# Feed-forward bias, mean-correction and gate-bias terms moved to 32-row matmuls that open four accumulation banks at a time, with their operands replicated over the four partition groups

A Trainium2 kernel in raw Bass for eight cores, reviewed for correctness before it was run.

## The reference

~~~python
import numpy as np
import jax
import jax.numpy as jnp
def _softmax(x, axis=-1):
    return jax.nn.softmax(x, axis=axis)
def _gelu(x):
    return jax.nn.gelu(x, approximate=True)
def _silu(x):
    return jax.nn.silu(x)
def _sigmoid(x):
    return jax.nn.sigmoid(x)
def _layernorm(x, axis=-1, eps=1e-5):
    m = jnp.mean(x, axis=axis, keepdims=True)
    v = jnp.var(x, axis=axis, keepdims=True)
    return (x - m) / jnp.sqrt(v + eps)
def _scatter_add(tgt, idx, src, axis=0):
    return tgt.at[idx].add(src)
def _segment_sum(src, seg, n):
    return jax.ops.segment_sum(src, seg, n)
kernel_name = 'mk_seq_preln_d1_jaxref_1024_4457af'
def setup_inputs(seed: int = 0):
    np.random.seed(seed)
    _w = jnp.asarray
    def _L0_attn_setup():
        import jax, jax.numpy as jnp
        import numpy as np
        from jax import lax
        DIM = 1024
        B, N = (4, 4096)
        def _rmsnorm(x, gamma):
            scale = jnp.asarray(x.shape[-1], x.dtype) ** 0.5
            norm = jnp.sqrt(jnp.sum(x * x, axis=-1, keepdims=True))
            return x / jnp.maximum(norm, 1e-12) * scale * gamma
        key = jax.random.key(seed)
        k1, k2 = jax.random.split(key)
        x = jax.random.normal(k1, (B, N, DIM), dtype=jnp.float32)
        w_qkva = jax.random.normal(k2, (3 * DIM, DIM), dtype=jnp.float32) * DIM ** (-0.5)
        gamma = jnp.ones((DIM,), dtype=jnp.float32)
        return {'x': x, 'w_qkva': w_qkva, 'gamma': gamma}
    _L0_attn_in = _L0_attn_setup()
    def _L0_ffn_setup():
        import jax, jax.numpy as jnp
        import numpy as np
        B, S, D, E, H = (4, 4096, 1024, 8, 128)
        key = jax.random.key(seed)
        ks = jax.random.split(key, 7)
        s_in = 1.0 / np.sqrt(D)
        s_h = 1.0 / np.sqrt(H)
        return {'x': jax.random.normal(ks[0], (B, S, D), dtype=jnp.float32), 'W1': jax.random.normal(ks[1], (E, D, H), dtype=jnp.float32) * s_in, 'b1': jax.random.normal(ks[2], (E, H), dtype=jnp.float32) * s_in, 'W2': jax.random.normal(ks[3], (E, H, D), dtype=jnp.float32) * s_h, 'b2': jax.random.normal(ks[4], (E, D), dtype=jnp.float32) * s_h, 'Wg': jax.random.normal(ks[5], (D, E), dtype=jnp.float32) * s_in, 'bg': jax.random.normal(ks[6], (E,), dtype=jnp.float32) * s_in}
    _L0_ffn_in = _L0_ffn_setup()
    _d = {
        "L0_attn_x": _L0_attn_in["x"],
        "L0_attn_w_qkva": _L0_attn_in["w_qkva"],
        "L0_attn_gamma": _L0_attn_in["gamma"],
        "L0_ffn_W1": _L0_ffn_in["W1"],
        "L0_ffn_b1": _L0_ffn_in["b1"],
        "L0_ffn_W2": _L0_ffn_in["W2"],
        "L0_ffn_b2": _L0_ffn_in["b2"],
        "L0_ffn_Wg": _L0_ffn_in["Wg"],
        "L0_ffn_bg": _L0_ffn_in["bg"],
    }
    _x0 = _d["L0_attn_x"]
    _d["L0_attn_x"] = jax.random.normal(jax.random.fold_in(jax.random.key(seed), 1), (8, 2048, 1024), dtype=_x0.dtype)
    del _x0
    return _d
def reference(L0_attn_x, L0_attn_w_qkva, L0_attn_gamma, L0_ffn_W1, L0_ffn_b1, L0_ffn_W2, L0_ffn_b2, L0_ffn_Wg, L0_ffn_bg):
    def _L0_attn_ref(x, w_qkva, gamma):
        import jax, jax.numpy as jnp
        import numpy as np
        from jax import lax
        DIM = 1024
        B, N = (4, 4096)
        def _rmsnorm(x, gamma):
            scale = jnp.asarray(x.shape[-1], x.dtype) ** 0.5
            norm = jnp.sqrt(jnp.sum(x * x, axis=-1, keepdims=True))
            return x / jnp.maximum(norm, 1e-12) * scale * gamma
        h = _rmsnorm(x, gamma)
        qkva = jnp.einsum('bnd,ed->bne', h, w_qkva)
        q, kv, a = jnp.split(qkva, 3, axis=-1)
        a = jax.nn.sigmoid(a)
        def binary_operator(e_i, e_j):
            a_i, kv_i = e_i
            a_j, kv_j = e_j
            return (a_j * a_i, a_j * kv_i + kv_j)
        _, y = lax.associative_scan(binary_operator, (a, kv), axis=1)
        return q * y
    def _L0_ffn_ref(x, W1, b1, W2, b2, Wg, bg):
        import jax, jax.numpy as jnp
        import numpy as np
        B, S, D, E, H = (4, 4096, 1024, 8, 128)
        gate = jax.nn.softmax(jnp.einsum('bsd,de->bse', x, Wg) + bg, axis=-1)
        h = jax.nn.relu(jnp.einsum('bsd,edh->bseh', x, W1) + b1)
        y = jnp.einsum('bseh,eho->bseo', h, W2) + b2
        out = jnp.einsum('bse,bseo->bso', gate, y)
        return out
    x = L0_attn_x
    x = x + _L0_attn_ref(_layernorm(x, axis=-1), L0_attn_w_qkva, L0_attn_gamma)
    x = x + _L0_ffn_ref(_layernorm(x, axis=-1), L0_ffn_W1, L0_ffn_b1, L0_ffn_W2, L0_ffn_b2, L0_ffn_Wg, L0_ffn_bg)
    return x
~~~

## The kernel before

This version passed the check below.

~~~python
import contextlib
import numpy as np
import concourse.bass as bass
import concourse.mybir as mybir
from concourse.bass_utils import run_bass_kernel_spmd
F32 = mybir.dt.float32
BF16 = mybir.dt.bfloat16
I32 = mybir.dt.int32
ALU = mybir.AluOpType
AF = mybir.ActivationFunctionType
AX = mybir.AxisListType
D = 1024
KC = 8
E = 8
H = 128
T = 2048
TC = 512
NCH = T // TC
NT = TC // 128
class Lane:
    def __init__(self, sem):
        self.sem = sem
        self.n = 0
        self.q = []
        self.met = {}
    def _waits(self, after):
        out = []
        for tok in after:
            if tok is None:
                continue
            sem, val = tok
            if self.met.get(sem, 0) < val:
                self.met[sem] = val
                out.append((sem, val))
        return out
    def do(self, fn, *after, tick=True):
        waits = self._waits(after)
        if tick:
            self.n += 1
        sem = self.sem
        def run(eng):
            for s, v in waits:
                eng.wait_ge(s, v)
            ins = fn(eng)
            if tick:
                ins.then_inc(sem, 1)
        self.q.append(run)
        return (sem, self.n)
    def dma(self, fn, chan, *after):
        waits = self._waits(after)
        chan.n += 16
        sem = chan.sem
        def run(eng):
            for s, v in waits:
                eng.wait_ge(s, v)
            fn(eng).then_inc(sem, 16)
        self.q.append(run)
        return (sem, chan.n)
    def wait(self, *after):
        waits = self._waits(after)
        def run(eng):
            for s, v in waits:
                eng.wait_ge(s, v)
        self.q.append(run)
class Chan:
    def __init__(self, sem):
        self.sem = sem
        self.n = 0
def build_program():
    nc = bass.Bass("TRN2", target_bir_lowering=False)
    din = lambda n, s: nc.dram_tensor(n, s, F32, kind="ExternalInput").ap()
    xd = din("xd", [NCH, 128, KC * TC])
    xt = din("xt", [NCH, 128, NT * D])
    wqd = din("wqd", [KC, 128, 3 * KC * 128])
    w1d = din("w1d", [128, E * KC * 128])
    w2d = din("w2d", [128, KC * E * 128])
    wgd = din("wgd", [128, KC * 16])
    b2d = din("b2d", [E, D])
    gamd = din("gamd", [128, KC])
    b1d = din("b1d", [32, E * H])
    nmd = din("nmd", [128, 1])
    bgd = din("bgd", [128, E])
    idd = din("idd", [128, 128])
    outd = nc.dram_tensor("outd", [NCH, 128, KC * TC], F32, kind="ExternalOutput").ap()
    gscr = nc.dram_tensor("gscr", [NCH, E, TC], BF16, kind="Internal").ap()
    stack = contextlib.ExitStack()
    with stack:
        sb = lambda n, s, dt: stack.enter_context(nc.sbuf_tensor(n, s, dt))
        wq = sb("wq", [128, KC, 3, KC, 128], BF16)
        w1 = sb("w1", [128, E, KC, 128], BF16)
        w2 = sb("w2", [128, KC, E, 128], BF16)
        wgx = sb("wgx", [128, KC, 32], BF16)
        w1b = sb("w1b", [128, E, 128], BF16)
        b2p = sb("b2p", [128, D], BF16)
        sele = sb("sele", [128, 32], BF16)
        selw = sb("selw", [128, 128], BF16)
        ones = sb("ones", [128, 128], BF16)
        ident = sb("ident", [128, 128], F32)
        identb = sb("identb", [128, 128], BF16)
        gam = sb("gam", [128, KC], F32)
        wgf = sb("wgf", [128, KC, 16], F32)
        nm = sb("nm", [128, 1], F32)
        bgr = sb("bgr", [128, E], F32)
        wgs = sb("wgs", [128, E], F32)
        xb = [sb(f"xb{i}", [128, KC, TC], F32) for i in range(2)]
        xtok = sb("xtok", [128, NT, D], F32)
        xn = sb("xn", [128, NT, D], BF16)
        pb = [sb(f"pb{i}", [128, KC, TC], BF16) for i in range(3)]
        h1g = sb("h1g", [128, E, TC], BF16)
        grep = sb("grep", [128, E, TC], BF16)
        NSQ = 4
        sqr = [sb(f"sqr{i}", [128, TC], BF16) for i in range(NSQ)]
        asig = [sb(f"asig{i}", [128, TC], F32) for i in range(2)]
        NSC = 4
        sc = [sb(f"sc{i}", [128, TC], F32) for i in range(NSC)]
        rowsb = sb("rowsb", [128, TC], F32)
        gro = [sb(f"gro{i}", [128, TC], BF16) for i in range(2)]
        carry = sb("carry", [128, KC], F32)
        tm = sb("tm", [128, NT, 128], F32)
        tmi = sb("tmi", [128, NT, 10], F32)
        s8 = sb("s8", [128, NT, E], F32)
        u8 = sb("u8", [128, NT, E], F32)
        hi2 = sb("hi2", [128, NT, 2], BF16)
        vv = sb("vv", [128, NT], F32)
        sd1 = sb("sd1", [128, NT], F32)
        aa = sb("aa", [128, NT], F32)
        bb = sb("bb", [128, NT], F32)
        rr = sb("rr", [128, NT], F32)
        r2 = sb("r2", [128, NT], F32)
        va = sb("va", [128, NT], F32)
        r1 = sb("r1", [128, NT], F32)
        nb1 = sb("nb1", [128, NT], F32)
        warm = sb("warm", [128, 2], F32)
        bst = sb("bst", [128, NT, 2, 6], F32)
        mv = sb("mv", [128, NT, 2], F32)
        tok_of = [xtok, w2[:].rearrange("p a b c -> p (a b c)").bitcast(F32).rearrange("p (i d) -> p i d", d=D),
                  xtok, xtok]
        h_of = [pb[0], pb[1], pb[1], pb[1]]
        xbf_of = [pb[2], pb[0], pb[2], pb[0]]
        ps = [stack.enter_context(nc.psum_tensor(f"ps{i}", [128, TC], F32)) for i in range(8)]
        NRING = 5
        psT = ps[7]
        psR = [ps[5], ps[6]]
        sem = lambda n: stack.enter_context(nc.semaphore(n))
        PE, ACT, DVE, POOL, SP = [Lane(sem(f"s_{n}")) for n in ("pe", "act", "dve", "pool", "sp")]
        chan = lambda n: Chan(sem(n))
        ms = {}
        ms["warm"] = DVE.do(lambda e: e.memset(warm[:], 1.0))
        ms["ones"] = POOL.do(lambda e: e.memset(ones[:], 1.0 / D))
        ms["se0"] = POOL.do(lambda e: e.memset(sele[:], 0.0))
        ms["sele"] = POOL.do(lambda e: e.memset(sele[:, 9:10], 1.0 / D), ms["se0"])
        ms["sw0"] = POOL.do(lambda e: e.memset(selw[:], 0.0))
        ms["selw"] = POOL.do(lambda e: e.memset(selw[:, 16:19], -1.0), ms["sw0"])
        ms["b2"] = POOL.do(lambda e: e.memset(b2p[:], 0.0))
        ms["tm"] = POOL.do(lambda e: e.memset(tm[:], 0.0))
        b1f = h1g[:].rearrange("p a b -> p (a b)").bitcast(F32)[:, 0:E * H]
        b1h = h1g[:, 4:6, :].rearrange("p a b -> p (a b)")
        ms["b1"] = POOL.do(lambda e: e.memset(b1f, 0.0))
        ms["wgx"] = POOL.do(lambda e: e.memset(wgx[:], 0.0))
        ms["junk"] = DVE.do(lambda e: e.memset(grep[:, 0, :], 0.0))
        id_t = SP.dma(lambda e: e.dma_start(out=ident[:], in_=idd), chan("d_id"))
        xt_ch = [chan(f"d_xt{i}") for i in range(NT)]
        xt_t = {0: []}
        for i in range(NT):
            xt_t[0].append(SP.dma(lambda e, i=i: e.dma_start(
                out=xtok[:, i, :], in_=xt[0, :, i * D:(i + 1) * D]), xt_ch[i]))
        gam_t = SP.dma(lambda e: e.dma_start(out=gam[:], in_=gamd), chan("d_gam"))
        wgf_t = SP.dma(lambda e: e.dma_start(out=wgf[:].rearrange("p a b -> p (a b)"), in_=wgd), chan("d_wg"))
        bg_t = SP.dma(lambda e: e.dma_start(out=bgr[:], in_=bgd), chan("d_bg"))
        nm_t = SP.dma(lambda e: e.dma_start(out=nm[:], in_=nmd), chan("d_nm"))
        b1_t = SP.dma(lambda e: e.dma_start(out=b1f[0:32, :], in_=b1d), chan("d_b1"), ms["b1"])
        ring = {"i": 0}
        ring_free = [None] * NRING
        sc_i = {"i": 0}
        sc_free = [None] * NSC
        as_free = [None] * 2
        sq_i = {"i": 0}
        sq_free = [None] * NSQ
        psR_free = [None, None]
        gro_free = [[], []]
        xn_free = [None] * NT
        st = {"psT": None, "rowsb": None, "tm": ms["tm"], "grep": None, "h1g": None, "carry": [None] * KC}
        C = [dict(x2=[None] * KC, xbf=[None] * KC, h=[None] * KC, bn=[None] * NT, xn=[None] * NT,
                  h1g=[None] * E) for _ in range(NCH)]
        x_t = {c: [None] * KC for c in range(NCH)}
        def load_xd(c, q, *after, lane=None):
            t = (lane or SP).dma(lambda e: e.dma_start(out=xb[c % 2][:, 2 * q:2 * q + 2, :],
                                             in_=xd[c, :, q * 1024:(q + 1) * 1024]), chan(f"d_xd{c}{q}"), *after)
            x_t[c][2 * q] = t
            x_t[c][2 * q + 1] = t
        def load_xt(c, i, *after, lane=None):
            xt_t.setdefault(c, [None] * NT)[i] = (lane or SP).dma(lambda e: e.dma_start(
                out=tok_of[c][:, i, :], in_=xt[c, :, i * D:(i + 1) * D]),
                xt_ch[i] if lane is None else chan(f"d_xtp{i}"), *after)
        def ring_take():
            b = ring["i"] % NRING
            ring["i"] += 1
            return b
        def sc_take():
            b = sc_i["i"] % NSC
            sc_i["i"] += 1
            return b
        def newton(v, v_tok, out_ap, *out_after):
            t = DVE.do(lambda e: e.tensor_scalar(rr[:].bitcast(I32), v[:].bitcast(I32), 1, None,
                                                 ALU.arith_shift_right), v_tok)
            t = DVE.do(lambda e: e.tensor_scalar(rr[:].bitcast(I32), rr[:].bitcast(I32), -1.0, 1597463007.0,
                                                 ALU.mult, ALU.add), t)
            for it in range(3):
                t = DVE.do(lambda e: e.tensor_tensor(aa[:], rr[:], rr[:], ALU.mult), t)
                t = DVE.do(lambda e: e.scalar_tensor_tensor(bb[:], aa[:], -0.5, v[:], ALU.mult, ALU.mult), t)
                if it < 2:
                    t = DVE.do(lambda e: e.scalar_tensor_tensor(rr[:], bb[:], 1.5, rr[:], ALU.add, ALU.mult), t)
                else:
                    t = DVE.do(lambda e: e.scalar_tensor_tensor(out_ap, bb[:], 1.5, rr[:], ALU.add, ALU.mult),
                               t, *out_after)
                if it == 0:
                    yield t
            yield t
        def ln1_bn(c, i, halves=(0, 1)):
            for h in halves:
                t = DVE.do(lambda e, h=h: e.bn_stats(
                    bst[:, i, h, :], tok_of[c][:, i, h * TC:(h + 1) * TC]), xt_t[c][i])
            if 1 in halves:
                C[c]["bn"][i] = DVE.do(lambda e: e.bn_aggr(mv[:, i, :], bst[:, i, :, :].rearrange("p a b -> p (a b)")), t)
        def ln1_small(c):
            t = DVE.do(lambda e: e.tensor_scalar_max(va[:], mv[:, :, 1], 9.765625e-33), C[c]["bn"][NT - 1])
            for t in newton(va, t, r1[:], C[c - 1]["xn"][NT - 1]):
                yield
            C[c]["r1"] = DVE.do(lambda e: e.scalar_tensor_tensor(nb1[:], mv[:, :, 0], -1.0, r1[:],
                                                                 ALU.mult, ALU.mult), t)
            yield
        def ln1_norm(c, i):
            C[c]["xn"][i] = ACT.do(lambda e: e.activation(xn[:, i, :], tok_of[c][:, i, :], AF.Identity,
                                                          bias=nb1[:, i:i + 1], scale=r1[:, i:i + 1]),
                                   C[c]["r1"], xn_free[i])
        def ln1_turn(c, kp):
            b = ring_take()
            pbf = ps[b][:].bitcast(BF16)
            dst = h_of[c]
            for k in (2 * kp, 2 * kp + 1):
                for i in range(NT):
                    off = (k % 2) * TC + i * 128
                    t = PE.do(lambda e, k=k, i=i, off=off: e.matmul(
                        pbf[:, off:off + 128], xn[:, i, k * 128:(k + 1) * 128], identb[:],
                        start=True, stop=True, is_transpose=True),
                        C[c]["xn"][i], ms["identb"], ring_free[b] if (k % 2 == 0 and i == 0) else None,
                        tick=(k % 2 == 1 and i == NT - 1))
            for k in (2 * kp, 2 * kp + 1):
                ev = ACT.do(lambda e, k=k: e.activation(dst[:, k, :], pbf[:, (k % 2) * TC:(k % 2 + 1) * TC], AF.Copy,
                                                        scale=gam[:, k:k + 1]), t, gam_t,
                            C[c - 1].get("pe_q") if c >= 2 else None)
                C[c]["h"][k] = ev
            ring_free[b] = ev
            if kp == 3:
                for i in range(NT):
                    xn_free[i] = t
        def ln1_turn_dma(c, i):
            t = SP.dma(lambda e: e.dma_start(out=h_of[c][:, :, i * 128:(i + 1) * 128], in_=xn[:, i, :],
                                             transpose=True),
                       turn_ch[i], C[c]["xn"][i], C[c - 1]["pe_q"])
            xn_free[i] = t
            C[c].setdefault("turned", []).append(t)
        def ln1_gamma(c, k):
            C[c]["h"][k] = DVE.do(lambda e: e.tensor_scalar_mul(h_of[c][:, k, :], h_of[c][:, k, :], gam[:, k:k + 1]),
                                  gam_t, *C[c]["turned"])
        def ln2_small(psT_tok):
            bc = lambda ap: ap.unsqueeze(2).broadcast_to([128, NT, E])
            t0 = DVE.do(lambda e: e.tensor_reduce(
                tmi[:], psT[:].rearrange("p (t g m) -> p t m g", g=4, m=32)[:, :, 0:10, :], AX.X, ALU.add), psT_tok)
            st["psT"] = t0
            t = DVE.do(lambda e: e.tensor_tensor(aa[:], tmi[:, :, 8], tmi[:, :, 8], ALU.mult), t0)
            t = DVE.do(lambda e: e.tensor_tensor(vv[:], tmi[:, :, 9], aa[:], ALU.subtract), t)
            t = DVE.do(lambda e: e.tensor_scalar(vv[:], vv[:], 0.0, 1e-5, ALU.max, ALU.add), t)
            u = DVE.do(lambda e: e.tensor_tensor(u8[:], wgs[:].unsqueeze(1).broadcast_to([128, NT, E]),
                                                 tmi[:, :, 8:9].broadcast_to([128, NT, E]), ALU.mult), wgs_tok)
            u = DVE.do(lambda e: e.tensor_tensor(s8[:], tmi[:, :, 0:8], u8[:], ALU.subtract), u)
            yield
            for r in newton(vv, t, r2[:]):
                yield
            t = DVE.do(lambda e: e.tensor_tensor(s8[:], s8[:], bc(r2[:]), ALU.mult), r, u)
            t = DVE.do(lambda e: e.tensor_tensor(s8[:], s8[:], bgr[:].unsqueeze(1).broadcast_to([128, NT, E]),
                                                 ALU.add), t, bg_t)
            t2 = DVE.do(lambda e: e.tensor_reduce(aa[:], s8[:], AX.X, ALU.max), t)
            t = DVE.do(lambda e: e.tensor_tensor(s8[:], s8[:], bc(aa[:]), ALU.subtract), t2)
            yield
            ex = ACT.do(lambda e: e.activation(u8[:], s8[:], AF.Exp), t)
            s = DVE.do(lambda e: e.tensor_tensor(vv[:], vv[:], r2[:], ALU.mult), r)
            h = DVE.do(lambda e: e.tensor_copy(hi2[:, :, 0], tmi[:, :, 8]))
            h2 = DVE.do(lambda e: e.tensor_copy(hi2[:, :, 1], vv[:]), s)
            for col, src in ((16, 0), (18, 0), (19, 1), (21, 1)):
                DVE.do(lambda e, col=col, src=src: e.tensor_copy(tm[:, :, col], hi2[:, :, src]), h2, st["tm"])
            DVE.do(lambda e: e.tensor_tensor(tm[:, :, 17], tmi[:, :, 8], hi2[:, :, 0], ALU.subtract), h2)
            DVE.do(lambda e: e.tensor_tensor(tm[:, :, 20], vv[:], hi2[:, :, 1], ALU.subtract), h2)
            yield
            s = DVE.do(lambda e: e.tensor_reduce(aa[:], u8[:], AX.X, ALU.add), ex)
            s = DVE.do(lambda e: e.reciprocal(bb[:], aa[:]), s)
            s = DVE.do(lambda e: e.tensor_tensor(tm[:, :, 0:8], u8[:], bc(bb[:]), ALU.mult), s, st["tm"])
            st["sm"] = DVE.do(lambda e: e.tensor_tensor(tm[:, :, 8:16], tm[:, :, 0:8], bc(r2[:]), ALU.mult), s)
            yield
        def cs_step(c, k):
            b = sq_i["i"] % NSQ
            sq_i["i"] += 1
            prior = {0: None, 1: C[0].get("pe_q"), 2: C[0].get("pe_h1"), 3: C[1].get("pe_h1")}[c]
            src = xb[c % 2][:, k, :]
            t1 = ACT.do(lambda e: e.activation(xbf_of[c][:, k, :], src, AF.Copy), C[c]["x2"][k], prior)
            t2 = ACT.do(lambda e: e.activation(sqr[b][:], src, AF.Square), C[c]["x2"][k], sq_free[b])
            C[c]["xbf"][k] = t1
            C[c].setdefault("cs", {})[k] = (b, t1, t2)
        def rows_step(c, k):
            bank = c % 2
            for kk in range(k - 3, k + 1):
                n = 2 * (kk % 2)
                b, t1, t2 = C[c]["cs"][kk]
                for w, src, tok in ((wgx[:, kk, :], xbf_of[c][:, kk, :], t1), (sele[:], sqr[b][:], t2)):
                    t = PE.do(lambda e, n=n, kk=kk, w=w, src=src: e.matmul(
                        psR[bank][32 * n:32 * n + 32, :], w, src, start=(kk < 2), stop=(kk > KC - 3)),
                        tok, psR_free[bank] if k == 3 else None, wg_t, ms["sele"])
                    n += 1
                sq_free[b] = t
            C[c]["rows"] = t
        def rows_out(c):
            t = ACT.do(lambda e: e.activation(rowsb[:], psR[c % 2][:], AF.Copy), C[c]["rows"], st["rowsb"])
            psR_free[c % 2] = t
            C[c]["rowsb"] = t
        def fwd_transposes(c):
            for i in range(NT):
                t = PE.do(lambda e, i=i: e.matmul(psT[:, i * 128:(i + 1) * 128], rowsb[:, i * 128:(i + 1) * 128],
                                                  ident[:], start=True, stop=True, is_transpose=True),
                          C[c]["rowsb"], st["psT"], id_t, tick=(i == NT - 1))
            st["rowsb"] = t
            C[c]["fwd"] = t
        turn_ch = [chan(f"d_turn{i}") for i in range(NT)]
        bounce_ch = {n: chan(f"d_b{n}") for n in ("go", "gi")}
        def back(c):
            for i in range(NT):
                t = PE.do(lambda e, i=i: e.matmul(psT[:, i * 128:(i + 1) * 128], tm[:, i, :],
                                                  ident[:], start=True, stop=True, is_transpose=True),
                          st["psT"], st["sm"], id_t, tick=(i == NT - 1))
            st["tm"] = t
            gb = gro[c % 2]
            ta = ACT.do(lambda e: e.activation(gb[:], psT[:], AF.Copy), t, *gro_free[c % 2])
            st["psT"] = ta
            C[c]["gro"] = ta
            go = SP.dma(lambda e: e.dma_start(out=gscr[c], in_=gb[E:2 * E, :]), bounce_ch["go"], ta)
            C[c]["gi"] = SP.dma(lambda e: e.dma_start(out=grep[:], in_=gscr[c].partition_broadcast(128)),
                                bounce_ch["gi"], go, st["grep"])
            gro_free[c % 2] = [go]
        wt = ACT.do(lambda e: e.activation(warm[:, 1:2], warm[:, 0:1], AF.Sqrt), ms["warm"])
        ms["identb"] = ACT.do(lambda e: e.activation(identb[:], ident[:], AF.Copy), id_t)
        turn_bank = [psT, psR[0], psR[1], ps[4]]
        def idle_mm(n):
            for _ in range(n):
                PE.do(lambda e: e.matmul(ps[3][:], grep[:, 0, 0:128], grep[:, 0, :], start=True, stop=True),
                      ms["junk"], tick=False)
        def quick_sd(c, lo, hi):
            t = DVE.do(lambda e: e.tensor_scalar_max(va[:, lo:hi], mv[:, lo:hi, 1], 9.765625e-33),
                       C[c]["bn"][hi - 1], C[0]["sd"] if c else None)
            return t
        def quick_sqrt(c, lo, hi, t):
            C[c]["sd"] = ACT.do(lambda e: e.activation(sd1[:, lo:hi], va[:, lo:hi], AF.Sqrt), t, wt)
        def quick_r(c, lo, hi):
            t = DVE.do(lambda e: e.reciprocal(r1[:, lo:hi], sd1[:, lo:hi]), C[c]["sd"],
                       C[c - 1]["xn"][NT - 1] if c else None)
            C[c]["r1"] = DVE.do(lambda e: e.scalar_tensor_tensor(nb1[:, lo:hi], mv[:, lo:hi, 0], -1.0, r1[:, lo:hi],
                                                                 ALU.mult, ALU.mult), t)
        def head_stats(i, halves=(0, 1)):
            ln1_bn(0, i, halves)
            if 1 in halves:
                quick_sqrt(0, i, i + 1, quick_sd(0, i, i + 1))
        def head_norm(i):
            quick_r(0, i, i + 1)
            ln1_norm(0, i)
        def head_turn(i):
            for k in (0, 2, 1, 3, 4, 6, 5, 7):
                off = (k % 4 // 2) * TC + i * 128
                t = PE.do(lambda e, k=k, off=off: e.matmul(
                    turn_bank[k // 4 * 2 + k % 2][:].bitcast(BF16)[:, off:off + 128], xn[:, i, k * 128:(k + 1) * 128],
                    identb[:], start=True, stop=True, is_transpose=True),
                    C[0]["xn"][i], ms["identb"], tick=(i == NT - 1 or k == KC - 1))
                if i == NT - 1:
                    C[0].setdefault("turn", {})[k] = t
            xn_free[i] = t
        idle_mm(32)
        head_stats(0)
        head_stats(1, (0,))
        head_norm(0)
        head_turn(0)
        idle_mm(3)
        head_stats(1, (1,))
        head_stats(2, (0,))
        head_norm(1)
        head_turn(1)
        idle_mm(3)
        head_stats(2, (1,))
        head_stats(3, (0,))
        head_norm(2)
        head_turn(2)
        idle_mm(3)
        head_stats(3, (1,))
        head_norm(3)
        head_turn(3)
        for k in range(KC):
            off = (k % 4 // 2) * TC
            src = turn_bank[k // 4 * 2 + k % 2][:].bitcast(BF16)[:, off:off + TC]
            if k % 2 == 0:
                C[0]["h"][k] = DVE.do(lambda e, k=k, src=src: e.tensor_scalar_mul(h_of[0][:, k, :], src, gam[:, k:k + 1]),
                                      C[0]["turn"][k | 2], gam_t)
            else:
                C[0]["h"][k] = ACT.do(lambda e, k=k, src=src: e.activation(h_of[0][:, k, :], src, AF.Copy,
                                                                           scale=gam[:, k:k + 1]),
                                      C[0]["turn"][k | 2], gam_t)
        ACT.do(lambda e: e.activation(warm[:, 1:2], warm[:, 0:1], AF.Sigmoid))
        st["psT"], psR_free[0], psR_free[1], ring_free[4] = [C[0]["h"][k] for k in (2, 3, 6, 7)]
        POOL.wait(xt_t[0][1])
        wq_t = [None] * KC
        def load_wq(j):
            if j == 0:
                wq_t[j] = [POOL.dma(lambda e, i=i: e.dma_start(
                    out=wq[:, 0, i], in_=wqd[0, :, i * 1024:(i + 1) * 1024]), chan(f"d_wq0{i}")) for i in range(3)]
            else:
                wq_t[j] = [POOL.dma(lambda e: e.dma_start(out=wq[:, j], in_=wqd[j]), chan(f"d_wq{j}"))] * 3
        for j in range(5):
            load_wq(j)
        wg_t = POOL.do(lambda e: e.tensor_copy(wgx[:, :, 0:16], wgf[:]), wgf_t, ms["wgx"])
        load_xt(1, 0, lane=POOL)
        load_xt(1, 1, lane=POOL)
        load_wq(5)
        load_xt(1, 2, lane=POOL)
        load_xt(1, 3, lane=POOL)
        load_wq(6)
        load_wq(7)
        load_xd(1, 0, lane=POOL)
        load_xd(1, 1, lane=POOL)
        w1_t, w2_t = [], []
        def load_w1(h):
            w1_t.append(POOL.dma(lambda e: e.dma_start(
                out=w1[:, 4 * h:4 * h + 4], in_=w1d[:, h * 4096:(h + 1) * 4096]), chan(f"d_w1{h}")))
        def load_w2():
            for h in range(2):
                w2_t.append(POOL.dma(lambda e, h=h: e.dma_start(
                    out=w2[:, 4 * h:4 * h + 4], in_=w2d[:, h * 4096:(h + 1) * 4096]), chan(f"d_w2{h}"),
                    C[1]["xn"][NT - 1]))
        load_w1(0)
        load_xd(1, 2, lane=POOL)
        load_w1(1)
        load_xd(1, 3, lane=POOL)
        b2_t = POOL.dma(lambda e: e.dma_start(out=b2p[0:E, :], in_=b2d), chan("d_b2"), ms["b2"])
        wgs_tok = None
        def gate_sums():
            for k in range(KC):
                t = PE.do(lambda e, k=k: e.matmul(psT[:, 0:E], ones[:], wgx[:, k, 0:E], start=(k == 0),
                                                  stop=(k == KC - 1)), wg_t, ms["ones"], st["psT"], tick=(k == KC - 1))
            t = DVE.do(lambda e: e.tensor_scalar_mul(wgs[:], psT[:, 0:E], float(D)), t)
            st["psT"] = t
            return t
        w1b_tok = [None, None]
        def w1_sums(h):
            b = ring_take()
            for k in range(KC):
                t = PE.do(lambda e, k=k: e.matmul(ps[b][:], selw[:], w1[:, 4 * h:4 * h + 4, k, :], start=(k == 0),
                                                  stop=(k == KC - 1)),
                          w1_t[h], ms["selw"], ring_free[b] if k == 0 else None, tick=(k == KC - 1))
            sl = slice(h * 512, (h + 1) * 512)
            t = DVE.do(lambda e: e.tensor_tensor(b1f[:, sl], ps[b][:], b1f[:, sl], ALU.add), t, b1_t)
            ring_free[b] = t
            t = DVE.do(lambda e: e.tensor_copy(b1h[:, sl], b1f[:, sl]), t)
            w1b_tok[h] = DVE.do(lambda e: e.scalar_tensor_tensor(
                w1b[:, 4 * h:4 * h + 4, :].rearrange("p a b -> p (a b)"), b1h[:, sl], nm[:, 0:1], b1f[:, sl],
                ALU.mult, ALU.add), t, nm_t)
            st["h1g"] = w1b_tok[h]
        def phase_a(c, hooks):
            h = C[c]["h"]
            hbc = h_of[c]
            xc = xb[c % 2]
            def hook(key):
                for fn in hooks.get(key, []):
                    fn()
            def group(j):
                banks = [ring_take() for _ in range(3)]
                ba, bk, bq = banks
                mm = [None] * 3
                def proj(i):
                    for k in range(KC):
                        mm[i] = PE.do(lambda e, k=k: e.matmul(
                            ps[banks[i]][:], wq[:, j, i, k, :], hbc[:, k, :], start=(k == 0),
                            stop=(k == KC - 1)), h[k] if j == 0 else None, wq_t[j][i],
                            ring_free[banks[i]] if k == 0 else None, tick=(k == KC - 1))
                proj(0)
                asl = j % 2
                sg = ACT.do(lambda e: e.activation(asig[asl][:], ps[ba][:], AF.Sigmoid), mm[0], as_free[asl])
                ring_free[ba] = sg
                hook((j, 0))
                proj(1)
                s = sc_take()
                init = 0.0 if c == 0 else carry[:, j:j + 1]
                sn = DVE.do(lambda e: e.tensor_tensor_scan(sc[s][:], asig[asl][:], ps[bk][:], init,
                                                           ALU.mult, ALU.add),
                            sg, mm[1], sc_free[s], st["carry"][j])
                as_free[asl] = sn
                ring_free[bk] = sn
                cy = DVE.do(lambda e: e.tensor_copy(carry[:, j:j + 1], sc[s][:, TC - 1:TC]), sn)
                st["carry"][j] = cy
                hook((j, 1))
                proj(2)
                at = DVE.do(lambda e: e.tensor_tensor(sc[s][:], ps[bq][:], sc[s][:], ALU.mult), mm[2], cy)
                ring_free[bq] = at
                if c == 0:
                    bx = ring_take()
                    for i in range(NT):
                        tx = PE.do(lambda e, i=i: e.matmul(
                            ps[bx][:, i * 128:(i + 1) * 128], xtok[:, i, j * 128:(j + 1) * 128], ident[:],
                            start=True, stop=True, is_transpose=True),
                            xt_t[0][i], id_t, ring_free[bx] if i == 0 else None, tick=(i == NT - 1))
                    x2 = DVE.do(lambda e: e.tensor_tensor(xc[:, j, :], ps[bx][:], sc[s][:], ALU.add), tx, at)
                    ring_free[bx] = x2
                    C[0]["tx"] = tx
                else:
                    x2 = POOL.do(lambda e: e.tensor_tensor(xc[:, j, :], xc[:, j, :], sc[s][:], ALU.add),
                                 at, x_t[c][j])
                sc_free[s] = x2
                C[c]["x2"][j] = x2
                if j == KC - 1:
                    C[c]["pe_q"] = mm[2]
                hook((j, 2))
            for j in range(KC):
                group(j)
        def phase_f(c, hooks):
            def hook(key):
                for fn in hooks.get(key, []):
                    fn()
            xc = xb[c % 2]
            gb = gro[c % 2]
            def expert(e_):
                b = ring_take()
                for k in range(KC):
                    PE.do(lambda e, k=k: e.matmul(ps[b][:], w1[:, e_, k, :], xbf_of[c][:, k, :],
                                                  start=(k == 0), stop=False),
                          C[c]["xbf"][k] if e_ == 0 else None, w1_t[e_ // 4],
                          ring_free[b] if k == 0 else None, tick=False)
                t = PE.do(lambda e: e.matmul(ps[b][:], w1b[:, e_, :], gb[:], start=False, stop=True),
                          C[c]["gro"], w1b_tok[e_ // 4])
                mt = DVE.do(lambda e: e.scalar_tensor_tensor(h1g[:, e_, :], ps[b][:], 0.0, grep[:, e_, :],
                                                             ALU.max, ALU.mult), t, C[c]["gi"], st["h1g"])
                ring_free[b] = mt
                C[c]["h1g"][e_] = mt
                C[c]["pe_h1"] = t
                if e_ == E - 1:
                    st["grep"] = mt
                hook(("h", e_))
            sts = [chan(f"d_st{c}{q}") for q in range(4)]
            step = 2 if c < NCH - 1 else 1
            C[c]["st"] = {}
            def outtile(d):
                b = ring_take()
                PE.do(lambda e: e.matmul(ps[b][:], b2p[:, d * 128:(d + 1) * 128], gb[:], start=True, stop=False),
                      C[c]["gro"], b2_t, ring_free[b], tick=False)
                for e_ in range(E):
                    t = PE.do(lambda e, e_=e_: e.matmul(ps[b][:], w2[:, d, e_, :], h1g[:, e_, :],
                                                        start=False, stop=(e_ == E - 1)),
                              C[c]["h1g"][e_], w2_t[d // 4], tick=(e_ == E - 1))
                o = DVE.do(lambda e: e.tensor_tensor(xc[:, d, :], ps[b][:], xc[:, d, :], ALU.add), t,
                           C[c]["cs"][d][1], C[c]["cs"][d][2])
                ring_free[b] = o
                if d % step == step - 1:
                    lo = d - step + 1
                    C[c]["st"][d // 2] = SP.dma(lambda e: e.dma_start(
                        out=outd[c, :, lo * TC:(d + 1) * TC], in_=xc[:, lo:d + 1, :]), sts[d // 2], o)
                if d == KC - 1:
                    st["h1g"] = t
                    gro_free[c % 2].append(t)
                if d % 2 == 1 and d > 2 and c + 2 < NCH:
                    load_xd(c + 2, d // 2 - 1, C[c]["st"][d // 2 - 1])
                hook(("y", d))
            for e_ in range(E):
                expert(e_)
            for d in range(KC):
                outtile(d)
            if c + 2 < NCH:
                load_xd(c + 2, 3, C[c]["st"][3])
        def add(hooks, key, fn):
            hooks.setdefault(key, []).append(fn)
        def slices(hooks, gen_fn, keys):
            box = {}
            def first():
                box["g"] = gen_fn()
                next(box["g"])
            add(hooks, keys[0], first)
            for key in keys[1:]:
                add(hooks, key, lambda: next(box["g"], None))
            add(hooks, keys[-1], lambda: [None for _ in box["g"]])
        def stat_hooks(hooks, c):
            for k in range(KC - 1):
                add(hooks, (k + 1, 2), lambda k=k: cs_step(c, k))
                if k == 3:
                    add(hooks, (k + 2, 0), lambda k=k: rows_step(c, k))
        def ln2_hooks(hooks, c, p):
            add(hooks, p[0], lambda: cs_step(c, KC - 1))
            add(hooks, p[1], lambda: rows_step(c, KC - 1))
            add(hooks, p[1], lambda: rows_out(c))
            add(hooks, p[2], lambda: fwd_transposes(c))
            slices(hooks, lambda: ln2_small(C[c]["fwd"]), p[3:9])
            add(hooks, p[9], lambda: back(c))
        A_PLACES = [(0, 2), (1, 0), (1, 2), (1, 2), (2, 2), (3, 2), (4, 0), (4, 2), (5, 0), (5, 2)]
        F_PLACES = [("h", 0), ("h", 1), ("h", 2), ("h", 2), ("h", 3), ("h", 4), ("h", 6), ("h", 7), ("y", 0), ("y", 1)]
        hk = {}
        stat_hooks(hk, 0)
        gate = {}
        quick = {}
        for lo, j in ((0, 4), (2, 5)):
            add(hk, (j, 2), lambda lo=lo: (ln1_bn(1, lo), ln1_bn(1, lo + 1), quick.update({lo: quick_sd(1, lo, lo + 2)})))
            add(hk, (j + 1, 0), lambda lo=lo: (quick_sqrt(1, lo, lo + 2, quick[lo]), quick_r(1, lo, lo + 2)))
            add(hk, (j + 1, 1), lambda lo=lo: (ln1_norm(1, lo), ln1_norm(1, lo + 1)))
        add(hk, (5, 0), lambda: gate.update(t=gate_sums()))
        for kp, p in enumerate([(6, 2), (6, 2), (7, 0), (7, 1)]):
            add(hk, p, lambda kp=kp: ln1_turn(1, kp))
        phase_a(0, hk)
        wgs_tok = gate["t"]
        load_w2()
        for i in range(NT):
            load_xt(2, i, C[0]["tx"])
        hk = {}
        ln2_hooks(hk, 0, A_PLACES)
        stat_hooks(hk, 1)
        add(hk, (6, 2), lambda: w1_sums(0))
        add(hk, (7, 2), lambda: w1_sums(1))
        phase_a(1, hk)
        def norm_hooks(hooks, c):
            for n in range(NT):
                add(hooks, ("h", n), lambda n=n: ln1_bn(c, n))
            slices(hooks, lambda: ln1_small(c), [("h", 4), ("h", 5), ("h", 6)])
            for n in range(NT):
                add(hooks, ("h", 7) if n < 2 else ("y", 0), lambda n=n: ln1_norm(c, n))
            for n in range(NT):
                add(hooks, ("y", 1), lambda n=n: ln1_turn_dma(c, n))
            for k in range(KC):
                add(hooks, ("y", 5 + k // 4), lambda k=k: ln1_gamma(c, k))
        hk = {}
        norm_hooks(hk, 2)
        phase_f(0, hk)
        for i in range(NT):
            load_xt(3, i, C[2]["xn"][i])
        hk = {}
        ln2_hooks(hk, 1, A_PLACES)
        stat_hooks(hk, 2)
        phase_a(2, hk)
        hk = {}
        norm_hooks(hk, 3)
        phase_f(1, hk)
        hk = {}
        ln2_hooks(hk, 2, A_PLACES)
        stat_hooks(hk, 3)
        phase_a(3, hk)
        hk = {}
        ln2_hooks(hk, 3, F_PLACES)
        phase_f(2, hk)
        phase_f(3, {})
        SP.wait(*[t for c in range(NCH) for t in C[c]["st"].values()])
        block = stack.enter_context(nc.Block())
        def put(lane):
            def body(eng):
                for fn in lane.q:
                    fn(eng)
            return body
        block.sync(put(SP))
        block.gpsimd(put(POOL))
        block.scalar(put(ACT))
        block.vector(put(DVE))
        block.tensor(put(PE))
    return nc
_NC = {}
def _get_nc():
    if "nc" not in _NC:
        _NC["nc"] = build_program()
    return _NC["nc"]
def kernel(L0_attn_x, L0_attn_w_qkva, L0_attn_gamma, L0_ffn_W1, L0_ffn_b1,
           L0_ffn_W2, L0_ffn_b2, L0_ffn_Wg, L0_ffn_bg):
    x = np.asarray(L0_attn_x, dtype=np.float32)
    nb = x.shape[0]
    wq = np.asarray(L0_attn_w_qkva, dtype=np.float32)
    wqr = wq.reshape(3, KC, 128, KC, 128)[[2, 1, 0]].transpose(1, 4, 0, 3, 2)
    w1 = np.asarray(L0_ffn_W1, dtype=np.float32).reshape(E, KC, 128, H).transpose(2, 0, 1, 3)
    w2 = np.asarray(L0_ffn_W2, dtype=np.float32).reshape(E, H, KC, 128).transpose(1, 2, 0, 3)
    wg = np.zeros((128, KC, 16), dtype=np.float32)
    wg[:, :, 0:E] = np.asarray(L0_ffn_Wg, dtype=np.float32).reshape(KC, 128, E).transpose(1, 0, 2)
    wg[:, :, E] = 1.0 / D
    b1r = np.zeros((32, E * H), dtype=np.float32)
    b1r[19:22] = np.asarray(L0_ffn_b1, dtype=np.float32).reshape(1, E * H)
    nmd = np.zeros((128, 1), dtype=np.float32)
    nmd[18] = -1.0
    nmd[21] = -1.0
    shared = {
        "wqd": np.ascontiguousarray(wqr).reshape(KC, 128, 3 * KC * 128),
        "w1d": np.ascontiguousarray(w1).reshape(128, E * KC * 128),
        "w2d": np.ascontiguousarray(w2).reshape(128, KC * E * 128),
        "wgd": wg.reshape(128, KC * 16),
        "b2d": np.ascontiguousarray(np.asarray(L0_ffn_b2, dtype=np.float32)),
        "gamd": np.ascontiguousarray(np.asarray(L0_attn_gamma, dtype=np.float32).reshape(KC, 128).T),
        "b1d": b1r,
        "nmd": nmd,
        "bgd": np.ascontiguousarray(np.broadcast_to(np.asarray(L0_ffn_bg, dtype=np.float32), (128, E))),
        "idd": np.eye(128, dtype=np.float32),
    }
    in_maps = []
    for b in range(nb):
        m = dict(shared)
        xc = x[b].reshape(NCH, TC, KC, 128)
        m["xd"] = np.ascontiguousarray(xc.transpose(0, 3, 2, 1)).reshape(NCH, 128, KC * TC)
        xq = x[b].reshape(NCH, NT, 128, D)
        m["xt"] = np.ascontiguousarray(xq.transpose(0, 2, 1, 3)).reshape(NCH, 128, NT * D)
        in_maps.append(m)
    res = run_bass_kernel_spmd(_get_nc(), in_maps, core_ids=list(range(nb)))
    out = np.empty((nb, T, D), dtype=np.float32)
    for b in range(nb):
        o = res.results[b]["outd"].reshape(NCH, 128, KC, TC)
        out[b] = o.transpose(0, 3, 2, 1).reshape(T, D)
    return out
~~~

## The change

Each expert tile and each output tile needs one extra matmul for its small correction terms, and only about 22 of that matmul's 128 contraction rows carry data. The change copies those rows into all four 32-partition groups of `gb`, `w1b` and `b2p`. `open_quad` then issues four K=32 matmuls, one per row group and each into its own PSUM bank, so that the array can run them side by side. They open the accumulation with `start=True`, and the K=128 matmuls of each tile accumulate on top and close it.

~~~diff
--- before.py
+++ after.py
@@ -76,9 +76,9 @@
     w2d = din("w2d", [128, KC * E * 128])
     wgd = din("wgd", [128, KC * 16])
     b2d = din("b2d", [E, D])
     gamd = din("gamd", [128, KC])
-    b1d = din("b1d", [32, E * H])
+    b1d = din("b1d", [8, E * H])
     nmd = din("nmd", [128, 1])
     bgd = din("bgd", [128, E])
     idd = din("idd", [128, 128])
     outd = nc.dram_tensor("outd", [NCH, 128, KC * TC], F32, kind="ExternalOutput").ap()
@@ -149,9 +149,10 @@
         ms["ones"] = POOL.do(lambda e: e.memset(ones[:], 1.0 / D))
         ms["se0"] = POOL.do(lambda e: e.memset(sele[:], 0.0))
         ms["sele"] = POOL.do(lambda e: e.memset(sele[:, 9:10], 1.0 / D), ms["se0"])
         ms["sw0"] = POOL.do(lambda e: e.memset(selw[:], 0.0))
-        ms["selw"] = POOL.do(lambda e: e.memset(selw[:, 16:19], -1.0), ms["sw0"])
+        ms["selw"] = POOL.do(lambda e: e.memset(
+            selw[:].rearrange("p (r m) -> p r m", m=32)[:, :, 16:19], -1.0), ms["sw0"])
         ms["b2"] = POOL.do(lambda e: e.memset(b2p[:], 0.0))
         ms["tm"] = POOL.do(lambda e: e.memset(tm[:], 0.0))
         b1f = h1g[:].rearrange("p a b -> p (a b)").bitcast(F32)[:, 0:E * H]
         b1h = h1g[:, 4:6, :].rearrange("p a b -> p (a b)")
@@ -167,9 +168,11 @@
         gam_t = SP.dma(lambda e: e.dma_start(out=gam[:], in_=gamd), chan("d_gam"))
         wgf_t = SP.dma(lambda e: e.dma_start(out=wgf[:].rearrange("p a b -> p (a b)"), in_=wgd), chan("d_wg"))
         bg_t = SP.dma(lambda e: e.dma_start(out=bgr[:], in_=bgd), chan("d_bg"))
         nm_t = SP.dma(lambda e: e.dma_start(out=nm[:], in_=nmd), chan("d_nm"))
-        b1_t = SP.dma(lambda e: e.dma_start(out=b1f[0:32, :], in_=b1d), chan("d_b1"), ms["b1"])
+        b1_ch = chan("d_b1")
+        for r in range(4):
+            b1_t = SP.dma(lambda e, r=r: e.dma_start(out=b1f[32 * r + 16:32 * r + 24, :], in_=b1d), b1_ch, ms["b1"])
         ring = {"i": 0}
         ring_free = [None] * NRING
         sc_i = {"i": 0}
         sc_free = [None] * NSC
@@ -263,8 +266,11 @@
         def ln1_gamma(c, k):
             C[c]["h"][k] = DVE.do(lambda e: e.tensor_scalar_mul(h_of[c][:, k, :], h_of[c][:, k, :], gam[:, k:k + 1]),
                                   gam_t, *C[c]["turned"])
         def ln2_small(psT_tok):
+            tmv = tm[:].rearrange("p t (r m) -> p t r m", m=32)
+            r4 = lambda ap: ap.unsqueeze(2).broadcast_to([128, NT, 4])
+            r48 = lambda ap: ap.unsqueeze(2).broadcast_to([128, NT, 4, E])
             bc = lambda ap: ap.unsqueeze(2).broadcast_to([128, NT, E])
             t0 = DVE.do(lambda e: e.tensor_reduce(
                 tmi[:], psT[:].rearrange("p (t g m) -> p t m g", g=4, m=32)[:, :, 0:10, :], AX.X, ALU.add), psT_tok)
             st["psT"] = t0
@@ -287,16 +293,20 @@
             s = DVE.do(lambda e: e.tensor_tensor(vv[:], vv[:], r2[:], ALU.mult), r)
             h = DVE.do(lambda e: e.tensor_copy(hi2[:, :, 0], tmi[:, :, 8]))
             h2 = DVE.do(lambda e: e.tensor_copy(hi2[:, :, 1], vv[:]), s)
             for col, src in ((16, 0), (18, 0), (19, 1), (21, 1)):
-                DVE.do(lambda e, col=col, src=src: e.tensor_copy(tm[:, :, col], hi2[:, :, src]), h2, st["tm"])
-            DVE.do(lambda e: e.tensor_tensor(tm[:, :, 17], tmi[:, :, 8], hi2[:, :, 0], ALU.subtract), h2)
-            DVE.do(lambda e: e.tensor_tensor(tm[:, :, 20], vv[:], hi2[:, :, 1], ALU.subtract), h2)
+                DVE.do(lambda e, col=col, src=src: e.tensor_copy(tmv[:, :, :, col], r4(hi2[:, :, src])),
+                       h2, st["tm"])
+            DVE.do(lambda e: e.tensor_tensor(tmv[:, :, :, 17], r4(tmi[:, :, 8]), r4(hi2[:, :, 0]), ALU.subtract), h2)
+            DVE.do(lambda e: e.tensor_tensor(tmv[:, :, :, 20], r4(vv[:]), r4(hi2[:, :, 1]), ALU.subtract), h2)
             yield
             s = DVE.do(lambda e: e.tensor_reduce(aa[:], u8[:], AX.X, ALU.add), ex)
             s = DVE.do(lambda e: e.reciprocal(bb[:], aa[:]), s)
-            s = DVE.do(lambda e: e.tensor_tensor(tm[:, :, 0:8], u8[:], bc(bb[:]), ALU.mult), s, st["tm"])
-            st["sm"] = DVE.do(lambda e: e.tensor_tensor(tm[:, :, 8:16], tm[:, :, 0:8], bc(r2[:]), ALU.mult), s)
+            s = DVE.do(lambda e: e.tensor_tensor(u8[:], u8[:], bc(bb[:]), ALU.mult), s)
+            DVE.do(lambda e: e.tensor_copy(tmv[:, :, :, 0:8], r48(u8[:])), s, st["tm"])
+            st["sm"] = DVE.do(lambda e: e.tensor_tensor(
+                tmv[:, :, :, 8:16], r48(u8[:]), r2[:].unsqueeze(2).unsqueeze(3).broadcast_to([128, NT, 4, E]),
+                ALU.mult), s)
             yield
         def cs_step(c, k):
             b = sq_i["i"] % NSQ
             sq_i["i"] += 1
@@ -443,9 +453,11 @@
         load_w1(0)
         load_xd(1, 2, lane=POOL)
         load_w1(1)
         load_xd(1, 3, lane=POOL)
-        b2_t = POOL.dma(lambda e: e.dma_start(out=b2p[0:E, :], in_=b2d), chan("d_b2"), ms["b2"])
+        b2_ch = chan("d_b2")
+        for r in range(4):
+            b2_t = POOL.dma(lambda e, r=r: e.dma_start(out=b2p[32 * r:32 * r + E, :], in_=b2d), b2_ch, ms["b2"])
         wgs_tok = None
         def gate_sums():
             for k in range(KC):
                 t = PE.do(lambda e, k=k: e.matmul(psT[:, 0:E], ones[:], wgx[:, k, 0:E], start=(k == 0),
@@ -529,17 +541,21 @@
                 for fn in hooks.get(key, []):
                     fn()
             xc = xb[c % 2]
             gb = gro[c % 2]
-            def expert(e_):
-                b = ring_take()
+            def open_quad(w, n, *after):
+                banks = [ring_take() for _ in range(4)]
+                free = [ring_free[b] for b in banks]
+                for r in range(4):
+                    PE.do(lambda e, r=r: e.matmul(ps[banks[r]][:], w(n + r)[32 * r:32 * r + 32, :],
+                                                  gb[32 * r:32 * r + 32, :], start=True, stop=False),
+                          C[c]["gro"], *free, *after, tick=False)
+                return banks
+            def expert(e_, b):
                 for k in range(KC):
-                    PE.do(lambda e, k=k: e.matmul(ps[b][:], w1[:, e_, k, :], xbf_of[c][:, k, :],
-                                                  start=(k == 0), stop=False),
-                          C[c]["xbf"][k] if e_ == 0 else None, w1_t[e_ // 4],
-                          ring_free[b] if k == 0 else None, tick=False)
-                t = PE.do(lambda e: e.matmul(ps[b][:], w1b[:, e_, :], gb[:], start=False, stop=True),
-                          C[c]["gro"], w1b_tok[e_ // 4])
+                    t = PE.do(lambda e, k=k: e.matmul(ps[b][:], w1[:, e_, k, :], xbf_of[c][:, k, :],
+                                                      start=False, stop=(k == KC - 1)),
+                              C[c]["xbf"][k] if e_ == 0 else None, w1_t[e_ // 4], tick=(k == KC - 1))
                 mt = DVE.do(lambda e: e.scalar_tensor_tensor(h1g[:, e_, :], ps[b][:], 0.0, grep[:, e_, :],
                                                              ALU.max, ALU.mult), t, C[c]["gi"], st["h1g"])
                 ring_free[b] = mt
                 C[c]["h1g"][e_] = mt
@@ -549,12 +565,9 @@
                 hook(("h", e_))
             sts = [chan(f"d_st{c}{q}") for q in range(4)]
             step = 2 if c < NCH - 1 else 1
             C[c]["st"] = {}
-            def outtile(d):
-                b = ring_take()
-                PE.do(lambda e: e.matmul(ps[b][:], b2p[:, d * 128:(d + 1) * 128], gb[:], start=True, stop=False),
-                      C[c]["gro"], b2_t, ring_free[b], tick=False)
+            def outtile(d, b):
                 for e_ in range(E):
                     t = PE.do(lambda e, e_=e_: e.matmul(ps[b][:], w2[:, d, e_, :], h1g[:, e_, :],
                                                         start=False, stop=(e_ == E - 1)),
                               C[c]["h1g"][e_], w2_t[d // 4], tick=(e_ == E - 1))
@@ -570,12 +583,16 @@
                     gro_free[c % 2].append(t)
                 if d % 2 == 1 and d > 2 and c + 2 < NCH:
                     load_xd(c + 2, d // 2 - 1, C[c]["st"][d // 2 - 1])
                 hook(("y", d))
-            for e_ in range(E):
-                expert(e_)
-            for d in range(KC):
-                outtile(d)
+            for q in (0, 4):
+                banks = open_quad(lambda n: w1b[:, n, :], q, w1b_tok[q // 4])
+                for i in range(4):
+                    expert(q + i, banks[i])
+            for q in (0, 4):
+                banks = open_quad(lambda n: b2p[:, n * 128:(n + 1) * 128], q, b2_t)
+                for i in range(4):
+                    outtile(q + i, banks[i])
             if c + 2 < NCH:
                 load_xd(c + 2, 3, C[c]["st"][3])
         def add(hooks, key, fn):
             hooks.setdefault(key, []).append(fn)
@@ -682,13 +699,14 @@
     w2 = np.asarray(L0_ffn_W2, dtype=np.float32).reshape(E, H, KC, 128).transpose(1, 2, 0, 3)
     wg = np.zeros((128, KC, 16), dtype=np.float32)
     wg[:, :, 0:E] = np.asarray(L0_ffn_Wg, dtype=np.float32).reshape(KC, 128, E).transpose(1, 0, 2)
     wg[:, :, E] = 1.0 / D
-    b1r = np.zeros((32, E * H), dtype=np.float32)
-    b1r[19:22] = np.asarray(L0_ffn_b1, dtype=np.float32).reshape(1, E * H)
-    nmd = np.zeros((128, 1), dtype=np.float32)
-    nmd[18] = -1.0
-    nmd[21] = -1.0
+    b1r = np.zeros((8, E * H), dtype=np.float32)
+    b1r[3:6] = np.asarray(L0_ffn_b1, dtype=np.float32).reshape(1, E * H)
+    nmd = np.zeros((4, 32, 1), dtype=np.float32)
+    nmd[:, 18] = -1.0
+    nmd[:, 21] = -1.0
+    nmd = nmd.reshape(128, 1)
     shared = {
         "wqd": np.ascontiguousarray(wqr).reshape(KC, 128, 3 * KC * 128),
         "w1d": np.ascontiguousarray(w1).reshape(128, E * KC * 128),
         "w2d": np.ascontiguousarray(w2).reshape(128, KC * E * 128),
~~~

## The check

The check is the build for the chip, then a run in the instruction-level simulator with its race detector on. The run must end, and the outputs must be finite and agree with the reference within bounds. The ways it can end:

A. it passes
B. a data race: two accesses to the same memory (SBUF, PSUM or DRAM) that nothing orders, a PSUM bank conflict among them
C. a semaphore race: a wait that different increments can meet, or an increment or clear that is not ordered with a wait and can change what the wait sees
D. deadlock or hang: instructions wait on each other for ever, whether the build finds the cycle, the simulator stops, or the run times out
E. NaN or inf turns up in an output or on the way
F. wrong values: finite, but they differ from the reference by more than the check allows
G. a read of memory that was never written or still holds another tile's data, or an access out of bounds
H. the build refuses the kernel: no space, an operand or instruction that the hardware rules do not allow, or a check of the builder such as low-precision accumulation
I. the chip stops the program with an error

## The review, before the run

**PSUM ring (highest risk).** `open_quad` takes four of the five banks at once. In ring positions, the quads of one `phase_f` take 0,1,2,3, then 4,0,1,2, then 3,4,0,1, then 2,3,4,0.
- `free` is read at the call. By then each bank's previous user has already stored its token in `ring_free`.
- The second quad waits for experts 0–2 and may overlap DVE's read of expert 3, which sits in position 3, a different bank.
- A hook calling `ring_take` while four banks are open would meet stale tokens. The `phase_f` hooks are `norm_hooks` (`ln1_turn_dma`, not `ln1_turn`) and `ln2_hooks` (`psR`, `psT`). Neither touches the ring. `w1_sums` and `ln1_turn` run in `phase_a`.

**Accumulation.** Each opener writes all 128 output partitions and 512 columns of its own bank with `start=True`, so it clears and sets the whole bank. The eight following matmuls use `start=False`, and the last one stops. The four row tiles of a quad target four different banks, so within a quad row tiles never share a bank. The next matmul into the first bank uses all rows and follows in PE order. The Trainium skill's TensorE page lists row tiles at 0/32/64/96, with the position taken from the operands' start partition, so `w(n + r)[32 * r:32 * r + 32, :]` is legal at r=3.

**Ticks.** Openers use `tick=False`. In `expert`, the tick moves to k=7, the last matmul, so `mt` and `pe_h1` still cover every read of `xbf`. `gro_free` receives the final output matmul, which follows the last read of `gb`.

**Deadlock.** Every wait names a token emitted earlier in Python order, and each lane keeps that order. No cycle can form. In `phase_f(2)`, `mt2` is queued before the first `ln2_small` slice, and the second quad needs only experts 0–2 on its recycled banks.

**Shared DMA semaphores.** Four loads on `b1_ch` give 4 × 16 = 64, and only the final token (64) is awaited. `b2_ch` is the same. No intermediate value is used. The previous version already did this with two stores per `sts` channel in the last chunk.

**Row layout.**
- `b1r[3:6]` loaded at `32 * r + 16` lands on rows 32r+19..21.
- `selw` columns 32r+16..18 put the negated sums on the matching rows.
- `nmd` is −1 at 32r+18 and 32r+21.
- `tmv` columns 16..21 match these rows.
- Rows 0–15 and 22–31 of `w1b` are zero: `b1f` is cleared, the `selw` columns are zero, and `nm` is zero.
- `b2p` holds b2 at 32r..32r+7 and zeros elsewhere, so each K=32 slice contains the whole correction exactly once.
- `gscr` still takes rows 8:16.

**DVE chain.** The in-place `u8` product waits on the reciprocal, which follows the reduction that reads `u8`. The copy waits on that product. `st["sm"]` is the later tick, so it covers the copy and all the column writes. Reuse of `tm` waits on `st["tm"]`. The next chunk's rewrite of `u8` comes after `mt`, which waits on `gi`, itself downstream of `sm`.

**Shapes.** `tmv[:, :, :, 8:16]`, `r48(u8[:])` and the doubly unsqueezed `r2` are all [128, 4, 4, 8], with three free dimensions. That fits the three 3-D patterns the skill's DVE operands page gives for tensor-tensor. The `r4` operands have two free dimensions. Host arrays match `[8, E*H]` and `[128, 1]`.

**Uninitialised reads.** `tm`, `b2p` and `b1f` are cleared in full before the partial writes. The DMA waits on `ms["b1"]` and `ms["b2"]` pass that ordering on to the readers.

**Numerics.** The products and the bf16 splits are the same, and only the order of the PSUM sums changes.

**Least trust:** `open_quad`, both for holding four of five banks and for the row-96 operand passing the builder.

A 83%, B 4%, C 2%, D 2%, E 1%, F 2%, G 1%, H 4%, I 1%.
Forecast: A.

## The result

The version passed the check. It also gave the right result on a Trainium2 chip.

## Which parts matter

Each of these was run through the same check:

- the change without its part at lines 153 to 171 (from `ms["selw"] = POOL.do(lambda e: e.memset(selw[:, 16:19], -1.0), ms["sw0`) of the kernel before: was refused by the build ("AssertionError: in_.size() = 8192, out.size() = 32768 in_.shape = (8, 1024), out.shape = (32, 1024) /   line 678, in build_program: block.sync(put(SP)) /   line 676, in body: fn(eng)")
- the change without its part at lines 297 to 447 (from `s = DVE.do(lambda e: e.tensor_tensor(tm[:, :, 0:8], u8[:], bc(bb[:]), `) of the kernel before: gave wrong values ("output 0 (8, 2048, 1024): relative error 2.265e-02 (under 2e-2 is asked for); farthest at (0, 455, 455): 39.30162048339844 for 38.96713638305664")

## Why

**Replication over the row groups.** `open_quad` gives tile `n + r` only the rows `32 * r` to `32 * r + 31` of `w(n + r)` and `gb`. The whole correction must therefore stand once in each group.

The second run decides this for the output tiles. It kept `tm` columns 0:16 and the b2 load in their old form, so gates and b2 reached group 0 only. `tm` and `b2p` are cleared in full beforehand, so groups 1 to 3 held zeros there rather than unwritten memory. By the code, output tiles 1, 2, 3, 5, 6 and 7 lose their gate-weighted b2 term. The experts keep theirs: columns 16 to 21 were still replicated, and rows 0 to 15 of `w1b` are zero.

The result was finite and wrong: relative error 2.265e-02 where under 2e-2 is asked for. The farthest point has feature index 455, and 455 // 128 = 3, one of the tiles that lose the term.

**The other replicated operands.** The first run settles little. It stopped at the build because the old load into `b1f[0:32, :]` met the new 8-row `b1d`: "in_.size() = 8192, out.size() = 32768". It shows that the two shapes belong together and nothing about values.

The correct layout follows from the code. `b1r[3:6]` loaded at `32 * r + 16` lands on rows 32r+19 to 32r+21. `selw` columns 32r+16 to 32r+18 put the negated weight sums beside it. `nmd[:, 18]` and `nmd[:, 21]` turn the third row of each triple into the low part of its bf16 split. With `nmd` set in group 0 only, groups 1 to 3 would hold the high part there, and the leading mean and bias products would count twice (not run).

**Four of five banks held open.** The quads take ring positions 0,1,2,3, then 4,0,1,2, then 3,4,0,1, then 2,3,4,0. The second quad reuses the banks of experts 0 to 2. Those experts have already stored `ring_free[b] = mt` when `free = [ring_free[b] for b in banks]` is read.

The tokens are safe because nothing else calls `ring_take` during `phase_f`. `norm_hooks` uses `ln1_turn_dma`, and `ln2_hooks` uses `psR` and `psT`. The hooks run after a tile has closed its bank and stored its token, so the next two slots after a quad's first tile would be the fifth bank and that closed bank. A hook there that took three ring slots would get the second tile's bank with the token of an earlier tile, and a start there would overwrite an open sum (not run).

**Accumulation.** Each opener writes 128 partitions by 512 columns of its own bank with `start=True`, and every later matmul has `start=False`. Had `expert` kept `start=(k == 0)`, its first matmul would have discarded the opener's terms (not run).

**Tick and wait counts.** The opener does not tick. The expert's tick moved to `tick=(k == KC - 1)`, so `mt` still waits for the last matmul of the sum. Four loads on `b1_ch`, and four on `b2_ch`, give 64, and readers wait on the last token, 64. A wait for 16 could have been met by a mixture of loads (not run).

**DVE order.** `u8` is normalised in place only after the reciprocal, which follows the sum that reads `u8`. `st["sm"]` is the last DVE write to `tm`, so the transposes in `back` wait for all of them.

**Not settled.** No run tests the ring, the start flags, `selw` or `nmd` alone. The passing version's own error is not shown, so its margin under 2e-2 is unknown. No timing shows that the four openers overlap.

## On a chip

The version also gave the right result on a Trainium2 chip, so a pass that holds only in the simulator is not in question for that run. The skill's TensorE page reports four K=32 row tiles running concurrently, and its PSUM page reports errors or wrong sums when different row tiles write one bank and quadrant at once; here each opener has its own bank. Whether the openers overlap in this kernel rests on nothing shown.

## The review in hindsight

The forecast was right. The deciding step was the row layout: it worked out that `b1r[3:6]`, `selw`, `nmd` and the `tmv` columns meet on the same rows of each group, and concluded that "each K=32 slice contains the whole correction exactly once". The run without the replicated gates and b2 shows that this condition matters for the output tiles.

The ring argument also holds. It counted the positions over all four quads and closed the hook question by naming `ln1_turn_dma` and the two phase-A hooks that use the ring. Its remark that a hook calling `ring_take` would meet stale tokens is too broad, since the next slot is the fifth bank, whose token is current. The doubt about the row-96 operand ended with the build accepting it.

The review gave no estimate of how large the error would be if a group were missed. The run with six output tiles lacking b2 went over the bound only narrowly, so a smaller omission might have gone unnoticed. This does not alter the verdict.

## What to carry to other kernels

When the K=128 matmuls of several tiles are replaced by one K=32 matmul per tile on different row groups, write out for each group which rows carry data in both operands, and check that every term of its tile is there exactly once. Rows cleared beforehand turn a missed replica into a finite error: in the run above, leaving out the replicated gates and b2 gave 2.265e-02 against a bound of 2e-2. Give the row tiles separate PSUM banks, set the start flag only on the opener, and check that no other code takes a bank from the ring while the group is open.
